# A change to a kernel

A Trainium2 kernel in Tile. Each change is traced through the code before it is run; then its result is given, and at the end why.

## The inputs

From the reference program:

~~~python
kernel_name = 'mk_sandwich_d1_jaxref_r4_343e3b'
_drawn_inputs = setup_inputs
def setup_inputs(seed: int=0):
    np.random.seed(seed)
    _w = jnp.asarray
    def _L0_attn_setup():
        import jax, jax.numpy as jnp
        import numpy as np
        H = 16
        G = 4
        THETA = 10000.0
        def _rope(x, cos, sin):
            x0 = x[..., ::2]
            x1 = x[..., 1::2]
            r0 = x0 * cos - x1 * sin
            r1 = x0 * sin + x1 * cos
            return jnp.stack([r0, r1], axis=-1).reshape(x.shape)
        key = jax.random.key(seed)
        ks = jax.random.split(key, 5)
        B, S, D = (2, 512, 256)
        return {'x': jax.random.normal(ks[0], (B, S, D), jnp.float32), 'Wq': jax.random.normal(ks[1], (D, D), jnp.float32) * 0.02, 'Wk': jax.random.normal(ks[2], (D, D // G), jnp.float32) * 0.02, 'Wv': jax.random.normal(ks[3], (D, D // G), jnp.float32) * 0.02, 'Wo': jax.random.normal(ks[4], (D, D), jnp.float32) * 0.02}
    _L0_attn_in = _L0_attn_setup()
    def _L0_ffn_setup():
        import jax, jax.numpy as jnp
        import numpy as np
        THRESH_FACTOR = 0.7
        def ternary_quantize(w):
            delta = THRESH_FACTOR * jnp.mean(jnp.abs(w))
            return jnp.where(w > delta, 1.0, jnp.where(w < -delta, -1.0, 0.0)).astype(w.dtype)
        key = jax.random.key(seed)
        k1, k2, k3 = jax.random.split(key, 3)
        B, S, D_IN, D_OUT = (8, 1024, 256, 256)
        inp = {'input': jax.random.normal(k1, (B, S, D_IN), dtype=jnp.float32), 'weight': jax.random.normal(k2, (D_OUT, D_IN), dtype=jnp.float32) * (1.0 / np.sqrt(D_IN)), 'alpha': jnp.ones((1,), dtype=jnp.float32), 'bias': jax.random.normal(k3, (D_OUT,), dtype=jnp.float32) * (1.0 / np.sqrt(D_IN))}
        return inp
    _L0_ffn_in = _L0_ffn_setup()
    _d = {'L0_attn_x': _L0_attn_in['x'], 'L0_attn_Wq': _L0_attn_in['Wq'], 'L0_attn_Wk': _L0_attn_in['Wk'], 'L0_attn_Wv': _L0_attn_in['Wv'], 'L0_attn_Wo': _L0_attn_in['Wo'], 'L0_ffn_weight': _L0_ffn_in['weight'], 'L0_ffn_alpha': _L0_ffn_in['alpha'], 'L0_ffn_bias': _L0_ffn_in['bias']}
    _x0 = _d['L0_attn_x']
    _d['L0_attn_x'] = jax.random.normal(jax.random.fold_in(jax.random.key(seed), 1), (8, 1024, 256), dtype=_x0.dtype)
    del _x0
    return _d
def setup_inputs(seed=0):
    import zlib
    import numpy as np
    out = dict(_drawn_inputs(seed))
    spreads = {}
    factors = {'L0_attn_Wq': 3.738, 'L0_attn_Wk': 3.697, 'L0_ffn_bias': 8.0}
    for name, (base, spread) in spreads.items():
        noise = np.random.default_rng([zlib.crc32(name.encode()), seed]).standard_normal(out[name].shape)
        drawn = base * np.exp(spread * noise) if base else spread * noise
        out[name] = jnp.asarray(drawn.astype(out[name].dtype))
    for name, factor in factors.items():
        out[name] = (out[name] * factor).astype(out[name].dtype)
    return out
~~~

## The kernel

This version passes the check below.

~~~python
from contextlib import ExitStack
import concourse.bass as bass
import concourse.tile as tile
from concourse import mybir
from concourse.masks import make_identity
from concourse._compat import with_exitstack
F32 = mybir.dt.float32
F32R = mybir.dt.float32r
AF = mybir.ActivationFunctionType
ALU = mybir.AluOpType
AX = mybir.AxisListType
PSUM = bass.MemoryType.PSUM
DRAM = bass.MemoryType.DRAM
P = 128
H = 16
HKV = 4
G = H // HKV
HD = 16
UT = 4
UQ = UT * P
EPS = 1e-5
THRESH_FACTOR = 0.7
@with_exitstack
def kernel_body(
    ctx: ExitStack,
    tc: tile.TileContext,
    x: bass.AP,
    w_q: bass.AP,
    w_k: bass.AP,
    w_v: bass.AP,
    w_o: bass.AP,
    ffn_w: bass.AP,
    alpha: bass.AP,
    bias: bass.AP,
    cos: bass.AP,
    sin: bass.AP,
    out: bass.AP,
):
    nc = tc.nc
    B, S, D = x.shape
    DK = HKV * HD
    ROT = D + DK
    QKV = ROT + DK
    ND = D // P
    NK = S // P
    UPB = S // UQ
    NU = B * UPB
    NROW = 3 * HD
    const = ctx.enter_context(tc.tile_pool(name="const", bufs=1))
    xp = ctx.enter_context(tc.tile_pool(name="xp", bufs=2))
    small = ctx.enter_context(tc.tile_pool(name="small", bufs=4))
    work = ctx.enter_context(tc.tile_pool(name="work", bufs=2))
    qkp = ctx.enter_context(tc.tile_pool(name="qkp", bufs=1))
    ep = ctx.enter_context(tc.tile_pool(name="ep", bufs=4))
    avp = ctx.enter_context(tc.tile_pool(name="avp", bufs=5))
    tailp = ctx.enter_context(tc.tile_pool(name="tailp", bufs=1))
    dram = ctx.enter_context(tc.tile_pool(name="dram", bufs=3, space=DRAM))
    ps_mx = ctx.enter_context(tc.tile_pool(name="ps_mx", bufs=2, space=PSUM))
    ps_e = ctx.enter_context(tc.tile_pool(name="ps_e", bufs=3, space=PSUM))
    ps_av = ctx.enter_context(tc.tile_pool(name="ps_av", bufs=1, space=PSUM))
    def load_x(u, tag, bufs):
        b, half = divmod(u, UPB)
        t = xp.tile([P, UT, D], F32, tag=tag, name=f"{tag}_{u}", bufs=bufs)
        nc.sync.dma_start(
            out=t, in_=x[b, half * UQ : (half + 1) * UQ, :].rearrange("(t p) d -> p t d", p=P)
        )
        return t
    x_sb = {0: load_x(0, "x", 2)}
    ident = const.tile([P, P], F32, name="ident")
    make_identity(nc, ident)
    mhalf = const.tile([P, 2], F32, name="mhalf")
    nc.gpsimd.memset(mhalf, -0.5)
    fill = const.tile([32, 2, P], F32, name="fill")
    for i, value in enumerate((0.0, -1.0)):
        nc.gpsimd.memset(fill[:, i, :], value)
    ident_r = const.tile([P, P], F32R, name="ident_r")
    nc.vector.tensor_copy(ident_r, ident)
    wqkv = tailp.tile([P, ND, QKV], F32, tag="hl0", name="wqkv")
    for src, lo, n in ((w_q, 0, D), (w_k, D, DK), (w_v, ROT, DK)):
        nc.sync.dma_start(
            out=wqkv[:, :, lo : lo + n], in_=src.rearrange("(c p) n -> p c n", p=P)
        )
    cos_sb = const.tile([P, NK, ROT // 2], F32, name="cos_sb")
    sin_sb = const.tile([P, NK, ROT], F32, name="sin_sb")
    fill_d = dram.tile([2, 32 * P], F32, tag="fill", name="fill_d", bufs=1)
    for half in range(UPB):
        ts = slice(half * UT, (half + 1) * UT)
        nc.sync.dma_start(out=cos_sb[:, ts, :], in_=cos[:, ts, :])
        nc.sync.dma_start(out=sin_sb[:, ts, :], in_=sin[:, ts, :])
        if half == 0:
            nc.sync.dma_start(out=fill_d.rearrange("i (p c) -> p i c", p=32), in_=fill)
            x_sb[1] = load_x(1, "x", 2)
    wo = tailp.tile([P, ND, D], F32, tag="hl1", name="wo")
    nc.sync.dma_start(out=wo, in_=w_o.rearrange("(c p) n -> p c n", p=P))
    bias_bc = const.tile([P, D], F32, name="bias_bc")
    nc.sync.dma_start(out=bias_bc, in_=bias.partition_broadcast(P))
    alpha_bc = const.tile([P, 1], F32, name="alpha_bc")
    nc.sync.dma_start(out=alpha_bc, in_=alpha.partition_broadcast(P))
    k_st, v_aug, q_st = [], [], []
    for i in range(2):
        q_st.append(const.tile([P, G, 2, UQ], F32R, name=f"q_st{i}"))
    for i in range(3):
        k_st.append(const.tile([P, 2, S], F32R, name=f"k_st{i}"))
        v_aug.append(const.tile([P, NK, HKV, 32], F32, name=f"v_aug{i}"))
    def fill_rows(st, value, lo, n):
        width = st.shape[1] * st.shape[2] * (st.shape[3] if len(st.shape) > 3 else 1)
        for a in range(2):
            dst = st[64 * a + lo : 64 * a + lo + n].bitcast(F32)
            nc.sync.dma_start(
                out=dst.rearrange("p j c t -> p (j c t)" if len(st.shape) > 3 else "p c t -> p (c t)"),
                in_=fill_d[value : value + 1, 0:width].to_broadcast([n, width]),
            )
    def fill_constant_parts(i):
        fill_rows(k_st[i], 1, NROW, 64 - NROW)
        nc.gpsimd.memset(v_aug[i], 1.0)
        if i == 1:
            fill_rows(q_st[i], 0, NROW, 64 - NROW)
    def split(eng, hi, lo, src):
        if eng is nc.vector:
            nc.scalar.copy(hi, src)
        else:
            eng.tensor_scalar(hi, src, 1.0, 0.0, ALU.mult, ALU.add)
        eng.tensor_tensor(lo, src, hi.bitcast(F32), ALU.subtract)
    def split_weights(w, name):
        parts = [const.tile(list(w.shape), F32R, name=name + l) for l in "hl"]
        split(nc.vector, parts[0], parts[1], w)
        return parts
    spare = [1]
    def psum(shape, name, dtype=F32):
        if spare[0]:
            spare[0] += 1
            if spare[0] % 5 < 2:
                return ps_mx.tile(shape, dtype, tag="sm", name=name)
        return ps_e.tile(shape, dtype, tag="se", name=name)
    wt = const.tile([P, ND, D], F32R, name="wt")
    def prepare_ffn_weight():
        ones = work.tile([P, P], F32, tag="qt", name="ones")
        nc.gpsimd.memset(ones, 1.0)
        fw = tailp.tile([P, ND, D], F32, tag="a0", name="fw")
        nc.sync.dma_start(out=fw, in_=ffn_w.rearrange("(c p) d -> p c d", p=P))
        part = small.tile([P, 1], F32, tag="part", name="part")
        nc.vector.tensor_reduce(part, fw, AX.XY, ALU.add, apply_absolute_value=True)
        tot = psum([P, 1], "tot")
        nc.tensor.matmul(tot, ones, part, start=True, stop=True)
        delta = small.tile([P, 2], F32, tag="delta", name="delta")
        nc.vector.tensor_scalar(
            delta[:, 0:1], tot, 1.0 / (D * D), THRESH_FACTOR, ALU.mult, ALU.mult
        )
        nc.vector.tensor_scalar(delta[:, 1:2], delta[:, 0:1], -1.0, None, ALU.mult)
        up = tailp.tile([P, ND, D], F32, tag="a1", name="up")
        down = tailp.tile([P, ND, D], F32, tag="x10", name="down")
        nc.vector.tensor_scalar(up, fw, delta[:, 0:1], None, ALU.is_gt)
        nc.vector.tensor_scalar(down, fw, delta[:, 1:2], None, ALU.is_lt)
        nc.vector.tensor_tensor(up, up, down, ALU.subtract)
        pt = psum([P, ND, D], "pt_w")
        for oc in range(ND):
            for dc in range(ND):
                nc.tensor.transpose(
                    pt[:, dc, oc * P : (oc + 1) * P], up[:, oc, dc * P : (dc + 1) * P], ident
                )
        nc.vector.tensor_copy(wt, pt)
    def ln_stats(src):
        mv = small.tile([P, 2, 2], F32, tag="mv", name="mv")
        for t in range(2):
            st = small.tile([P, 6], F32, tag="bnst", name="bnst")
            nc.vector.bn_stats(st, src[:, t, :])
            nc.vector.bn_aggr(mv[:, t, :], st)
        sc = small.tile([P, 2, 2], F32, tag="lnsc", name="lnsc")
        nc.gpsimd.tensor_scalar(sc[:, 1, :], mv[:, :, 1], EPS, 1.0, ALU.add, ALU.mult)
        nc.gpsimd.tensor_tensor(sc[:, 1, :], sc[:, 1, :], mhalf, ALU.pow)
        nc.gpsimd.tensor_scalar(sc[:, 0, :], mv[:, :, 0], -1.0, 0.0, ALU.mult, ALU.add)
        return sc
    def ln_apply(eng, dst, src, sc):
        for t in range(2):
            eng.tensor_scalar(
                dst[:, t, :],
                src[:, t, :],
                sc[:, 0, t : t + 1],
                sc[:, 1, t : t + 1],
                ALU.add,
                ALU.mult,
            )
    def transposed(src, tag, name):
        pt = psum([P, 2, ND, P], f"pt_{name}", F32R)
        for t in range(2):
            for c in range(ND):
                nc.tensor.transpose(pt[:, t, c, :], src[:, t, c * P : (c + 1) * P], ident_r)
        dst = work.tile([P, 2, ND, P], F32R, tag=tag, name=name)
        nc.scalar.copy(dst, pt.bitcast(F32))
        return dst
    TERMS = ((0, 0), (0, 1), (1, 0))
    def product(out, xt, t, w, terms=TERMS):
        steps = [(i, j, c) for i, j in terms for c in range(ND)]
        for k, (i, j, c) in enumerate(steps):
            nc.tensor.matmul(
                out, xt[i][:, t, c, :], w[j][:, c, :], start=(k == 0), stop=(k == len(steps) - 1)
            )
    dq = {}
    class Project:
        def __init__(self, u, ln_eng, eng):
            self.u, self.eng = u, eng
            self.b, self.half = divmod(u, UPB)
            self.xs, self.xt = [], {}
            if u != 1:
                xn_all = qkp.tile([P, UT, D], F32, tag="xn", name=f"xn_{u}")
                xs_all = qkp.tile([P, 2, UT, D], F32R, tag="hl", name=f"xs_{u}")
            for p in range(2):
                ts = slice(2 * p, 2 * p + 2)
                if u != 1:
                    xn, xs = xn_all[:, ts, :], xs_all[:, :, ts, :]
                else:
                    xn = tailp.tile([P, 2, D], F32, tag=f"xn{p}", name=f"xn_{u}_{p}")
                    xs = ep.tile([P, 2, 2, D], F32R, tag="e", name=f"xs_{u}_{p}")
                xin = x_sb[u][:, ts, :]
                ln_apply(ln_eng, xn, xin, ln_stats(xin))
                split(ln_eng, xs[:, 0], xs[:, 1], xn)
                self.xs.append(xs)
        def x(self, p, l):
            self.xt[p, l] = transposed(self.xs[p][:, l], f"xt{l}", f"xt{l}_{self.u}_{p}")
        def p(self, t):
            u, ts, eng = self.u, self.half * UT + t, self.eng
            if t == 0:
                self.rot = qkp.tile([P, UT, ROT], F32, tag="xn", name=f"rot_{u}")
            pq = psum([P, QKV], f"pq_{u}_{t}")
            product(pq, [self.xt[t // 2, l] for l in range(2)], t % 2, wqkv_s)
            nc.scalar.copy(
                v_aug[self.b % 3][:, ts, :, 0:HD],
                pq[:, ROT:].rearrange("p (r d) -> p r d", d=HD),
            )
            qk = pq[:, :ROT]
            if eng is not nc.vector:
                qk = work.tile([P, ROT], F32, tag="qk", name=f"qk_{u}_{t}")
                nc.scalar.copy(qk, pq[:, :ROT])
            rot = self.rot[:, t, :]
            eng.tensor_tensor(
                rot.rearrange("p (i e) -> p i e", e=2),
                qk.rearrange("p (i e) -> p i e", e=2),
                cos_sb[:, ts, :].unsqueeze(2).to_broadcast([P, ROT // 2, 2]),
                ALU.mult,
            )
            t2 = work.tile([P, ROT], F32, tag="t2", name=f"t2_{u}_{t}")
            eng.tensor_tensor(t2[:, 0::2], qk[:, 1::2], sin_sb[:, ts, 0::2], ALU.mult)
            eng.tensor_tensor(t2[:, 1::2], qk[:, 0::2], sin_sb[:, ts, 1::2], ALU.mult)
            eng.tensor_tensor(rot, rot, t2, ALU.add)
        def split(self, dst, pt, name):
            if self.eng is not nc.vector:
                qt = work.tile([P, UQ], F32, tag="qt", name=name)[: pt.shape[0]]
                if len(pt.shape) == 3:
                    qt = qt.rearrange("p (c k) -> p c k", c=ND)
                nc.scalar.copy(qt, pt)
                pt = qt
            split(self.eng, dst[:, 0], dst[:, 1], pt)
        def q(self, p):
            u = self.u
            if p == 0:
                self.hl = qkp.tile([P, 2, 3, UQ], F32R, tag="hl", name=f"hl_{u}")
            pt = psum([P, ND, 2 * P], f"ptq_{u}_{p}")
            for c in range(ND):
                for t in range(2):
                    nc.tensor.transpose(
                        pt[:, c, t * P : (t + 1) * P],
                        self.rot[:, 2 * p + t, c * P : (c + 1) * P],
                        ident,
                    )
            tok = slice(2 * p * P, 2 * (p + 1) * P)
            self.split(self.hl[:, :, 0:ND, tok], pt, f"qt_{u}_{p}")
        def k(self):
            u = self.u
            pt = psum([DK, UQ], f"ptk_{u}")
            for t in range(UT):
                nc.tensor.transpose(pt[:, t * P : (t + 1) * P], self.rot[:, t, D:ROT], ident)
            self.split(self.hl[:DK, :, ND, :], pt, f"kt_{u}")
            if u > 0:
                self.k_over_dram()
        def k_over_dram(self):
            u = self.u
            dk = dram.tile([2, DK, UQ], F32, tag="dk", name=f"dk_{u}")
            nc.sync.dma_start(
                out=dk.rearrange("l p t -> p l t"), in_=self.hl[:DK, :, ND, :].bitcast(F32)
            )
            dq[u] = dram.tile([2, P, ND, UQ], F32, tag="dq", name=f"dq_{u}")
            nc.sync.dma_start(
                out=dq[u].rearrange("l p c t -> p l c t"), in_=self.hl[:, :, 0:ND, :].bitcast(F32)
            )
            keys = slice(self.half * UQ, (self.half + 1) * UQ)
            src = dk.rearrange("l (r a d) t -> a l d r t", a=2, d=HD)
            for a in range(2):
                for band, l in enumerate((0, 0, 1)):
                    row = 64 * a + HD * band
                    nc.sync.dma_start(
                        out=k_st[self.b % 3][row : row + HD, :, keys].bitcast(F32), in_=src[a, l]
                    )
    def stack_first(pr):
        sel = ep.tile([P, 2, G, P], F32R, tag="e", name="sel")
        nc.vector.memset(sel.bitcast(F32), 0.0)
        rows = sel.rearrange("p l j (a b d) -> p l j a b d", a=2, d=HD)
        eye = ident.rearrange("p (a j d) -> p j a d", a=2, d=HD)
        for j in range(G):
            nc.vector.tensor_copy(
                rows[:, 0, j, :, 0:3:2, :],
                eye[:, j].unsqueeze(2).to_broadcast([P, 2, 2, HD]),
            )
            nc.vector.tensor_copy(rows[:, 1, j, :, 1, :], eye[:, j])
        selk = ep.tile([DK, 2, 2, P], F32R, tag="e", name="selk")
        nc.vector.memset(selk.bitcast(F32), 0.0)
        rows = selk.rearrange("p l r (a b d) -> p l r a b d", a=2, d=HD)
        eye = ident[:DK, :DK].rearrange("p (r a d) -> p r a d", a=2, d=HD)
        for r in range(2):
            nc.vector.tensor_copy(
                rows[:, 0, r, :, 0:2, :], eye[:, r].unsqueeze(2).to_broadcast([DK, 2, 2, HD])
            )
            nc.vector.tensor_copy(rows[:, 1, r, :, 2, :], eye[:, r])
        return sel, selk
    def pick_rows(pr, sels):
        sel, selk = sels
        def picked(weights, parts, name):
            ps = psum([P, UQ], name)
            for l in range(2):
                nc.tensor.matmul(ps, weights[l], parts[l], start=(l == 0), stop=(l == 1))
            return ps
        for r in range(2):
            ps = picked(
                [selk[:, l, r, :] for l in range(2)],
                [pr.hl[:DK, l, ND, :] for l in range(2)],
                f"pk_{r}",
            )
            for a in range(2):
                rows = slice(64 * a, 64 * a + NROW)
                (nc.vector.tensor_copy, nc.scalar.copy)[a](k_st[0][rows, r, 0:UQ], ps[rows])
        for j in range(G):
            for c in range(ND):
                ps = picked(
                    [sel[:, l, j, :] for l in range(2)],
                    [pr.hl[:, l, c, :] for l in range(2)],
                    f"pq_{j}_{c}",
                )
                (nc.vector.tensor_copy, nc.scalar.copy)[c](q_st[0][:, j, c, :], ps)
    def stack_queries(u):
        for a in range(2):
            for band, l in enumerate((0, 1, 0)):
                row = 64 * a + HD * band
                nc.sync.dma_start(
                    out=q_st[u % 2][row : row + HD].bitcast(F32),
                    in_=dq[u][l, 64 * a : 64 * a + 64].rearrange("(j d) c t -> d j c t", d=HD),
                )
        if u > 1:
            fill_rows(q_st[u % 2], 0, NROW, 2)
    mx = {}
    def max_step(k):
        if k < 2 * NK:
            q, m = divmod(k, UT)
            return q % 2, q // 2 * UT + m
        return divmod(k, NK)
    def max_half(k, r2):
        i, m = max_step(k)
        u, j = divmod(i, G)
        ch, t = divmod(m, UT)
        ks = k_st[(u // UPB) % 3]
        if m == 0 and r2 == 0:
            mx[i] = small.tile([P, 2, UT, 2, 2], F32, tag="mx", name=f"mx_{i}")
        sc = ps_mx.tile([P, 2, 512], F32, tag="sm", name=f"sm_{i}_{m}_{r2}")
        for a in range(2):
            rows = slice(64 * a, 64 * a + 64)
            nc.tensor.matmul(
                sc[:, a, :],
                q_st[u % 2][rows, j, r2, t * P : (t + 1) * P],
                ks[rows, r2, ch * 512 : (ch + 1) * 512],
                start=True,
                stop=True,
            )
        nc.vector.tensor_reduce(mx[i][:, ch, t, :, r2], sc, AX.X, ALU.max)
    mhl = {}
    def shift_split(i):
        m = mx.pop(i)
        mc = small.tile([P, UT, 2, 2], F32, tag="mc", name=f"mc_{i}")
        nc.vector.tensor_tensor(mc, m[:, 0], m[:, 1], ALU.max)
        hl = mhl[i] = small.tile([P, UT, 2, 2, 2], F32R, tag="mhl", name=f"mhl_{i}")
        nc.vector.tensor_copy(hl[:, :, :, 0, :], mc)
        nc.vector.tensor_tensor(
            hl[:, :, :, 1, :], mc, hl[:, :, :, 0, :].bitcast(F32), ALU.subtract
        )
    def shift_rows(i):
        u, j = divmod(i, G)
        hl = mhl.pop(i)
        pm = psum([8, UQ], f"pm_{i}", F32R)
        for t in range(UT):
            nc.tensor.transpose(
                pm[:, t * P : (t + 1) * P],
                hl[:, t].rearrange("p a l r -> p (a l r)"),
                ident_r,
            )
        mh = work.tile([8, UQ], F32, tag="mh", name=f"mh_{i}")
        nc.scalar.copy(mh, pm.bitcast(F32))
        for a in range(2):
            for l in range(2):
                row, src = 64 * a + NROW + l, 4 * a + 2 * l
                nc.sync.dma_start(
                    out=q_st[u % 2][row : row + 1, j, :, :].bitcast(F32), in_=mh[src : src + 2, :]
                )
    es, av_ps, av_sb = {}, {}, {}
    def exp_half(n, r2):
        i, kt = divmod(n, NK)
        u, j = divmod(i, G)
        ks = k_st[(u // UPB) % 3]
        e = es[n, r2] = ep.tile([P, 2, 512], F32, tag="e", name=f"e_{i}_{kt}_{r2}")
        for a in range(2):
            rows = slice(64 * a, 64 * a + 64)
            sc = ps_e.tile([P, 512], F32, tag="se", name=f"se_{i}_{kt}_{r2}_{a}")
            nc.tensor.matmul(
                sc,
                ks[rows, r2, kt * P : (kt + 1) * P],
                q_st[u % 2][rows, j, r2, :],
                start=True,
                stop=True,
            )
            nc.scalar.activation(e[:, a, :], sc, AF.Exp, scale=1.0 / D**0.5)
    def av_step(n):
        i, kt = divmod(n, NK)
        u, j = divmod(i, G)
        va = v_aug[(u // UPB) % 3]
        if kt == 0:
            av_ps[0] = ps_av.tile([P, UQ], F32, tag="av", name=f"av_{i}")
        e = [es.pop((n, r2)) for r2 in range(2)]
        for r in (1, 2, 3, 0):
            nc.tensor.matmul(
                av_ps[0][32 * r : 32 * r + 32, :],
                va[:, kt, r, :],
                e[r // 2][:, r % 2, :],
                start=(kt == 0),
                stop=(kt == NK - 1),
            )
        if kt == NK - 1:
            a = avp.tile([P, UQ], F32, tag="avsb", name=f"avsb_{i}")
            nc.scalar.copy(a, av_ps[0])
            av_sb[u, j] = a
    class Tail:
        def __init__(self, u, eng):
            self.u, self.eng = u, eng
            self.xr = load_x(u, "xr", 1)
            self.on, self.hl, self.xt, self.x1 = {}, {}, {}, {}
        def n(self, t):
            u, p = self.u, t // 2
            pt = psum([P, G, HKV, 32], f"po_{u}_{t}")
            for j in range(G):
                nc.tensor.transpose(
                    pt[:, j].rearrange("p r d -> p (r d)"),
                    av_sb[u, j][:, t * P : (t + 1) * P],
                    ident,
                )
            rec = small.tile([P, G, HKV], F32, tag="rec", name=f"rec_{u}_{t}")
            nc.vector.reciprocal(rec, pt[:, :, :, HD])
            if t % 2 == 0:
                self.on[p] = tailp.tile([P, 2, D], F32, tag=f"xn{p}", name=f"on_{u}_{p}")
            nc.vector.tensor_tensor(
                self.on[p][:, t % 2, :].rearrange("p (r j d) -> p j r d", r=HKV, d=HD),
                pt[:, :, :, 0:HD],
                rec.unsqueeze(3).to_broadcast([P, G, HKV, HD]),
                ALU.mult,
            )
            if t % 2:
                self.split(p, self.on[p])
        def split(self, p, src):
            hl = tailp.tile([P, 2, 2, D], F32R, tag=f"hl{p}", name=f"hl_{self.u}_{p}")
            split(self.eng, hl[:, 0], hl[:, 1], src)
            self.hl[p] = hl
        def o(self, p, l):
            self.xt[p, l] = transposed(self.hl[p][:, l], f"ot{l}", f"ot{l}_{self.u}_{p}")
        x = o
        def w(self, p):
            u, eng, ts = self.u, self.eng, slice(2 * p, 2 * p + 2)
            pa = psum([P, 2, D], f"pa_{u}_{p}")
            for t in range(2):
                product(pa[:, t, :], [self.xt[p, l] for l in range(2)], t, wo_s)
            a = tailp.tile([P, 2, D], F32, tag=f"a{p}", name=f"a_{u}_{p}")
            nc.scalar.copy(a, pa)
            ln_apply(eng, a, a, ln_stats(a))
            x1 = self.x1[p] = tailp.tile([P, 2, D], F32, tag=f"x1{p}", name=f"x1_{u}_{p}")
            eng.tensor_tensor(x1, a, self.xr[:, ts, :], ALU.add)
            xn = tailp.tile([P, 2, D], F32, tag=f"xn{p}", name=f"xn_{u}_{p}")
            ln_apply(eng, xn, x1, ln_stats(x1))
            self.split(p, xn)
        def f(self, p):
            u, eng = self.u, self.eng
            pf = psum([P, 2, D], f"pf_{u}_{p}")
            for t in range(2):
                product(
                    pf[:, t, :], [self.xt[p, l] for l in range(2)], t, [wt], ((0, 0), (1, 0))
                )
            f = tailp.tile([P, 2, D], F32, tag=f"a{p}", name=f"f_{u}_{p}")
            nc.scalar.activation(f, pf, AF.Identity, scale=alpha_bc)
            eng.tensor_tensor(f, f, bias_bc.unsqueeze(1).to_broadcast([P, 2, D]), ALU.add)
            ln_apply(eng, f, f, ln_stats(f))
            eng.tensor_tensor(self.x1[p], self.x1[p], f, ALU.add)
            b, half = divmod(u, UPB)
            lo = half * UQ + 2 * p * P
            nc.sync.dma_start(
                out=out[b, lo : lo + 2 * P, :].rearrange("(t p) d -> p t d", p=P), in_=self.x1[p]
            )
    LEAD = 13
    SPU = G * NK
    NSTEP = NU * SPU
    todo = {}
    def at(step, f, *args):
        assert step >= -LEAD
        todo.setdefault(step, []).append((f, args))
    projects, tails = {}, {}
    def begin_project(u, ln_eng=nc.gpsimd, eng=nc.gpsimd):
        projects[u] = Project(u, ln_eng, eng)
    def begin_tail(u, eng=nc.gpsimd):
        tails[u] = Tail(u, eng)
    def part(of, u, name, *args):
        getattr(of[u], name)(*args)
    wo_s = []
    def prepare_weights():
        wo_s.extend(split_weights(wo, "wo"))
        prepare_ffn_weight()
    def load(u):
        x_sb[u] = load_x(u, "x", 2)
    P_PARTS = (
        (13, "x", 0, 0), (14, "x", 0, 1), (18, "x", 1, 0), (22, "x", 1, 1), (23, "p", 0),
        (24, "p", 1), (25, "p", 2), (26, "p", 3), (29, "q", 0), (30, "q", 1), (32, "k"),
    )
    T_PARTS = (
        (2, "n", 0), (3, "n", 1), (4, "n", 2), (5, "n", 3), (6, "o", 0, 0), (7, "o", 0, 1),
        (8, "w", 0), (9, "o", 1, 0), (10, "o", 1, 1), (11, "w", 1), (15, "x", 0, 0),
        (16, "x", 0, 1), (17, "f", 0), (19, "x", 1, 0), (20, "x", 1, 1), (21, "f", 1),
    )
    for k, (_, *p) in enumerate(P_PARTS):
        at(-LEAD + k // 2, part, projects, 1, *p)
        at((-3, -3, -2, -2, -1, -1, -1, -1, 2, 3, 4)[k], part, projects, 2, *p)
    at(-LEAD + 6, stack_queries, 1)
    at(-LEAD + 6, begin_project, 2)
    at(-LEAD + 6, prepare_weights)
    at(-LEAD + 9, fill_constant_parts, 1)
    at(-LEAD + 9, fill_constant_parts, 2)
    for u in range(3, NU):
        start = SPU * (u - 3)
        at(start - 3, load, u)
        at(start + 5, begin_project, u)
        for k, *p in P_PARTS:
            at(start + k, part, projects, u, *p)
    for u in range(2, NU):
        at(SPU * (u - 1) + 1, stack_queries, u)
    for u in range(NU - 1):
        start = SPU * (u + 1)
        at(start + 1, begin_tail, u)
        for k, *p in T_PARTS:
            at(start + k, part, tails, u, *p)
    with tc.manual_schedule(engines={mybir.EngineType.PE}):
        begin_project(0, nc.vector, nc.vector)
        wqkv_s = split_weights(wqkv, "wqkv")
        fill_constant_parts(0)
        for _, *p in P_PARTS[:8]:
            part(projects, 0, *p)
        begin_project(1, nc.vector)
        sels = stack_first(projects[0])
        for _, *p in P_PARTS[8:]:
            part(projects, 0, *p)
        pick_rows(projects[0], sels)
        load(2)
        spare[0] = 0
        due = {}
        for n in range(-LEAD, NSTEP + 1):
            k = n + LEAD
            for r2 in range(2):
                if 0 <= n < NSTEP:
                    exp_half(n, r2)
                if k < NSTEP:
                    max_half(k, r2)
                if r2 == 0 and n > 0:
                    av_step(n - 1)
            if k < NSTEP:
                i, m = max_step(k)
                if m == NK - 1:
                    shift_split(i)
                    due[k + (2 if i else 1)] = i
            if k in due:
                shift_rows(due.pop(k))
            for f, args in todo.pop(n, ()):
                f(*args)
        assert not todo and not due
        spare[0] = 1
        begin_tail(NU - 1, nc.vector)
        for _, *p in T_PARTS:
            part(tails, NU - 1, *p)
def _tables(S, D, DK):
    import numpy as np
    inv = np.float32(1.0) / np.float32(10000.0) ** (
        np.arange(0, D, 2, dtype=np.float32) / np.float32(D)
    )
    ang = np.arange(S, dtype=np.float32)[:, None] * inv[None, :]
    ang = np.concatenate([ang] + [ang[:, : HD // 2]] * (DK // HD), axis=1)
    c, s = np.cos(ang), np.sin(ang)
    sin = np.stack([-s, s], axis=-1).reshape(S, D + DK)
    return [
        np.ascontiguousarray(a.reshape(S // P, P, -1).transpose(1, 0, 2)).astype(np.float32)
        for a in (c, sin)
    ]
_INS = [
    "L0_attn_x",
    "L0_attn_Wq",
    "L0_attn_Wk",
    "L0_attn_Wv",
    "L0_attn_Wo",
    "L0_ffn_weight",
    "L0_ffn_alpha",
    "L0_ffn_bias",
]
def kernel(**inputs):
    import numpy as np
    import concourse.bacc as bacc
    from concourse.bass_utils import run_bass_kernel_spmd
    nc = bacc.Bacc("TRN2", target_bir_lowering=False, num_devices=1)
    given = {name: np.ascontiguousarray(inputs[name]) for name in _INS}
    shape = given["L0_attn_x"].shape
    cos, sin = _tables(shape[1], shape[2], given["L0_attn_Wk"].shape[1])
    given["rope_cos"], given["rope_sin"] = cos, sin
    arrays, args = {}, []
    for name, a in given.items():
        arrays[f"in_{name}"] = a
        args.append(
            nc.dram_tensor(
                f"in_{name}", a.shape, mybir.dt.from_np(a.dtype), kind="ExternalInput"
            ).ap()
        )
    args.append(nc.dram_tensor("out_x", shape, F32, kind="ExternalOutput").ap())
    with tile.TileContext(nc, schedule_with_timeline_sim=True) as tc:
        kernel_body(tc, *args)
    r = run_bass_kernel_spmd(nc, [arrays], core_ids=[0])
    return r.results[0]["out_x"]
~~~

## The check

Each version is built for the chip and then run in the instruction-level simulator with its race detector on. The run must end, and the outputs must be finite and agree with the reference within bounds. A version can fail by a data race, a semaphore race, a deadlock, NaN or inf, wrong values, a read of memory that it has not written, or a refusal by the build. The simulator fills memory that was never written with NaN and refuses most reads of bytes that still belong to an earlier tile. Tile gives a tile its slot at its first write; tiles of one tag take their slots in the order in which the code first writes them, while other ready work may be reordered; a deadlock over slots is found when the kernel is built. The race detector takes semaphore waits and drains, with what follows from them, as order. Queue order serves between TensorE's matmuls and transposes, except in the row-tile case below; on another engine it does not order a compute instruction's write after an earlier compute instruction's read, whatever the distance. It also counts as data races, when nothing orders them, two engines on one PSUM bank and 32-partition quadrant, reads included; two matmuls from different row tiles of one tiling mode into one bank and quadrant; and two Pool instructions in which different Q7 cores both read or both write the same 16 partitions, the cores being counted from each operand's start partition. A wait on an engine's compute instruction covers its earlier compute instructions. Most reads of SBUF or PSUM bytes last written under another tensor's name are refused, padding included.

## Change 1, to the kernel above

~~~diff
--- before.py
+++ after.py
@@ -61,9 +61,9 @@
     def load_x(u, tag, bufs):
         b, half = divmod(u, UPB)
         t = xp.tile([P, UT, D], F32, tag=tag, name=f"{tag}_{u}", bufs=bufs)
-        nc.sync.dma_start(
-            out=t, in_=x[b, half * UQ : (half + 1) * UQ, :].rearrange("(t p) d -> p t d", p=P)
-        )
+        src = x[b, half * UQ : (half + 1) * UQ, :].rearrange("(t p) d -> p t d", p=P)
+        for ts in (slice(0, 2), slice(2, 4)) if u == 0 else (slice(0, 4),):
+            nc.sync.dma_start(out=t[:, ts, :], in_=src[:, ts, :])
         return t
     x_sb = {0: load_x(0, "x", 2)}
     ident = const.tile([P, P], F32, name="ident")
@@ -198,23 +198,28 @@
     dq = {}
     class Project:
         def __init__(self, u, ln_eng, eng):
-            self.u, self.eng = u, eng
+            self.u, self.ln_eng, self.eng = u, ln_eng, eng
             self.b, self.half = divmod(u, UPB)
-            self.xs, self.xt = [], {}
+            self.xt, self.sc = {}, {}
             if u != 1:
-                xn_all = qkp.tile([P, UT, D], F32, tag="xn", name=f"xn_{u}")
-                xs_all = qkp.tile([P, 2, UT, D], F32R, tag="hl", name=f"xs_{u}")
-            for p in range(2):
-                ts = slice(2 * p, 2 * p + 2)
-                if u != 1:
-                    xn, xs = xn_all[:, ts, :], xs_all[:, :, ts, :]
-                else:
-                    xn = tailp.tile([P, 2, D], F32, tag=f"xn{p}", name=f"xn_{u}_{p}")
-                    xs = ep.tile([P, 2, 2, D], F32R, tag="e", name=f"xs_{u}_{p}")
-                xin = x_sb[u][:, ts, :]
-                ln_apply(ln_eng, xn, xin, ln_stats(xin))
-                split(ln_eng, xs[:, 0], xs[:, 1], xn)
-                self.xs.append(xs)
+                xn = qkp.tile([P, UT, D], F32, tag="xn", name=f"xn_{u}")
+                xs = qkp.tile([P, 2, UT, D], F32R, tag="hl", name=f"xs_{u}")
+                self.xn = [xn[:, 2 * p : 2 * p + 2, :] for p in range(2)]
+                self.xs = [xs[:, :, 2 * p : 2 * p + 2, :] for p in range(2)]
+            else:
+                self.xn = [
+                    tailp.tile([P, 2, D], F32, tag=f"xn{p}", name=f"xn_{u}_{p}") for p in range(2)
+                ]
+                self.xs = [
+                    ep.tile([P, 2, 2, D], F32R, tag="e", name=f"xs_{u}_{p}") for p in range(2)
+                ]
+        def stats(self, p):
+            self.sc[p] = ln_stats(x_sb[self.u][:, 2 * p : 2 * p + 2, :])
+        def norm(self, p):
+            xin = x_sb[self.u][:, 2 * p : 2 * p + 2, :]
+            ln_apply(self.ln_eng, self.xn[p], xin, self.sc[p])
+        def split_x(self, p):
+            split(self.ln_eng, self.xs[p][:, 0], self.xs[p][:, 1], self.xn[p])
         def x(self, p, l):
             self.xt[p, l] = transposed(self.xs[p][:, l], f"xt{l}", f"xt{l}_{self.u}_{p}")
         def p(self, t):
@@ -290,7 +295,7 @@
                     nc.sync.dma_start(
                         out=k_st[self.b % 3][row : row + HD, :, keys].bitcast(F32), in_=src[a, l]
                     )
-    def stack_first(pr):
+    def row_pickers():
         sel = ep.tile([P, 2, G, P], F32R, tag="e", name="sel")
         nc.vector.memset(sel.bitcast(F32), 0.0)
         rows = sel.rearrange("p l j (a b d) -> p l j a b d", a=2, d=HD)
@@ -311,30 +316,31 @@
             )
             nc.vector.tensor_copy(rows[:, 1, r, :, 2, :], eye[:, r])
         return sel, selk
-    def pick_rows(pr, sels):
-        sel, selk = sels
-        def picked(weights, parts, name):
+    class PickRows:
+        def __init__(self, pr, sels):
+            self.pr, (self.sel, self.selk) = pr, sels
+        def picked(self, weights, parts, name):
             ps = psum([P, UQ], name)
             for l in range(2):
                 nc.tensor.matmul(ps, weights[l], parts[l], start=(l == 0), stop=(l == 1))
             return ps
-        for r in range(2):
-            ps = picked(
-                [selk[:, l, r, :] for l in range(2)],
-                [pr.hl[:DK, l, ND, :] for l in range(2)],
+        def k(self, r):
+            ps = self.picked(
+                [self.selk[:, l, r, :] for l in range(2)],
+                [self.pr.hl[:DK, l, ND, :] for l in range(2)],
                 f"pk_{r}",
             )
             for a in range(2):
                 rows = slice(64 * a, 64 * a + NROW)
                 (nc.vector.tensor_copy, nc.scalar.copy)[a](k_st[0][rows, r, 0:UQ], ps[rows])
-        for j in range(G):
-            for c in range(ND):
-                ps = picked(
-                    [sel[:, l, j, :] for l in range(2)],
-                    [pr.hl[:, l, c, :] for l in range(2)],
-                    f"pq_{j}_{c}",
-                )
-                (nc.vector.tensor_copy, nc.scalar.copy)[c](q_st[0][:, j, c, :], ps)
+        def q(self, j, c):
+            ps = self.picked(
+                [self.sel[:, l, j, :] for l in range(2)],
+                [self.pr.hl[:, l, c, :] for l in range(2)],
+                f"pqs_{j}_{c}",
+            )
+            copy = nc.vector.tensor_copy if j < 1 and c == 0 else nc.scalar.copy
+            copy(q_st[0][:, j, c, :], ps)
     def stack_queries(u):
         for a in range(2):
             for band, l in enumerate((0, 1, 0)):
@@ -505,7 +511,11 @@
         todo.setdefault(step, []).append((f, args))
     projects, tails = {}, {}
     def begin_project(u, ln_eng=nc.gpsimd, eng=nc.gpsimd):
-        projects[u] = Project(u, ln_eng, eng)
+        pr = projects[u] = Project(u, ln_eng, eng)
+        for p in range(2):
+            pr.stats(p)
+            pr.norm(p)
+            pr.split_x(p)
     def begin_tail(u, eng=nc.gpsimd):
         tails[u] = Tail(u, eng)
     def part(of, u, name, *args):
@@ -525,14 +535,20 @@
         (8, "w", 0), (9, "o", 1, 0), (10, "o", 1, 1), (11, "w", 1), (15, "x", 0, 0),
         (16, "x", 0, 1), (17, "f", 0), (19, "x", 1, 0), (20, "x", 1, 1), (21, "f", 1),
     )
-    for k, (_, *p) in enumerate(P_PARTS):
-        at(-LEAD + k // 2, part, projects, 1, *p)
-        at((-3, -3, -2, -2, -1, -1, -1, -1, 2, 3, 4)[k], part, projects, 2, *p)
-    at(-LEAD + 6, stack_queries, 1)
-    at(-LEAD + 6, begin_project, 2)
-    at(-LEAD + 6, prepare_weights)
+    x_parts, p_parts = [p for _, *p in P_PARTS[:4]], [p for _, *p in P_PARTS[4:8]]
+    q_parts = [p for _, *p in P_PARTS[8:]]
+    first = lambda name, *args: getattr(picks[0], name)(*args)
+    for k, f in enumerate((("q", 1, 0), ("q", 1, 1), ("q", 2, 0), ("q", 2, 1), ("q", 3, 0), ("q", 3, 1))):
+        at(-LEAD + k // 2, first, *f)
+    for k, p in enumerate(p_parts[1:] + q_parts):
+        at(-LEAD + (0, 1, 2, 3, 3, 4)[k], part, projects, 1, *p)
+    at(-LEAD + 4, stack_queries, 1)
+    at(-LEAD + 5, begin_project, 2)
+    at(-LEAD + 7, prepare_weights)
     at(-LEAD + 9, fill_constant_parts, 1)
     at(-LEAD + 9, fill_constant_parts, 2)
+    for k, p in enumerate(x_parts + p_parts + q_parts):
+        at((-3, -3, -2, -2, -1, -1, -1, -1, 2, 3, 4)[k], part, projects, 2, *p)
     for u in range(3, NU):
         start = SPU * (u - 3)
         at(start - 3, load, u)
@@ -546,38 +562,70 @@
         at(start + 1, begin_tail, u)
         for k, *p in T_PARTS:
             at(start + k, part, tails, u, *p)
-    with tc.manual_schedule(engines={mybir.EngineType.PE}):
-        begin_project(0, nc.vector, nc.vector)
+    def step(n):
+        k = n + LEAD
+        for r2 in range(2):
+            if 0 <= n < NSTEP:
+                exp_half(n, r2)
+            if k < NSTEP:
+                max_half(k, r2)
+            if r2 == 0:
+                if k in due:
+                    shift_rows(due.pop(k))
+                for f, args in todo.pop(n, ()):
+                    f(*args)
+                if n > 0:
+                    av_step(n - 1)
+        if k < NSTEP:
+            i, m = max_step(k)
+            if m == NK - 1:
+                shift_split(i)
+                due[k + (3 if i else 1)] = i
+    E = mybir.EngineType
+    due, picks = {}, []
+    with tc.manual_schedule(engines={E.PE, E.DVE, E.Activation, E.Pool}):
+        sels = row_pickers()
+        first_two = projects[0], projects[1] = [
+            Project(u, nc.vector, e) for u, e in enumerate((nc.vector, nc.gpsimd))
+        ]
+        p0, p1 = first_two
+        for f in (p0.stats, p0.norm, p0.split_x):
+            for p in range(2):
+                f(p)
         wqkv_s = split_weights(wqkv, "wqkv")
         fill_constant_parts(0)
-        for _, *p in P_PARTS[:8]:
+        for p in x_parts:
             part(projects, 0, *p)
-        begin_project(1, nc.vector)
-        sels = stack_first(projects[0])
-        for _, *p in P_PARTS[8:]:
-            part(projects, 0, *p)
-        pick_rows(projects[0], sels)
+        p0.p(0)
+        p1.stats(0)
+        p1.stats(1)
+        p0.p(1)
+        p1.norm(0)
+        p1.norm(1)
+        p0.p(2)
+        p1.split_x(0)
+        p1.split_x(1)
+        p0.q(0)
+        p0.p(3)
+        p1.x(0, 0)
+        p1.x(0, 1)
+        p0.k()
+        p0.q(1)
+        p1.x(1, 0)
+        p1.x(1, 1)
+        picks.append(PickRows(p0, sels))
+        for r in range(2):
+            picks[0].k(r)
+        for c in range(ND):
+            picks[0].q(0, c)
+        p1.p(0)
         load(2)
         spare[0] = 0
-        due = {}
-        for n in range(-LEAD, NSTEP + 1):
-            k = n + LEAD
-            for r2 in range(2):
-                if 0 <= n < NSTEP:
-                    exp_half(n, r2)
-                if k < NSTEP:
-                    max_half(k, r2)
-                if r2 == 0 and n > 0:
-                    av_step(n - 1)
-            if k < NSTEP:
-                i, m = max_step(k)
-                if m == NK - 1:
-                    shift_split(i)
-                    due[k + (2 if i else 1)] = i
-            if k in due:
-                shift_rows(due.pop(k))
-            for f, args in todo.pop(n, ()):
-                f(*args)
+        for n in range(-LEAD, 0):
+            step(n)
+    with tc.manual_schedule(engines={E.PE}):
+        for n in range(0, NSTEP + 1):
+            step(n)
         assert not todo and not due
         spare[0] = 1
         begin_tail(NU - 1, nc.vector)
~~~

### Trace

1. The hunks in order.
- `load_x`: unit 0 is loaded by two DMAs into halves of one `x` (or `xr`) tile.
- `Project`: the constructor only names `xn` and `xs`; the work moves to `stats`, `norm` and `split_x`.
- `stack_first` becomes `row_pickers` (two `e` tiles).
- `pick_rows` becomes `PickRows.k` and `.q`; five or more `q_st[0]` copies move to ScalarE, and the names become `pqs_`.
- `begin_project` calls the new methods.
- The todo table moves unit 1's parts, six picks, `begin_project(2)` and `prepare_weights`.
- `step(n)`: `shift_rows` and todo work go before `av_step`, and the due offset goes from 2 to 3.
- The prologue runs under a four-engine manual order; the main loop keeps PE only.

2. `load_x`. `(slice(0, 2), slice(2, 4)) if u == 0 else (slice(0, 4),)` parses as one conditional. Do the halves cover t=0..3 of [128,4,256]? `t[:, 0:2]` and `t[:, 2:4]` do, with matching source slices. `Tail(0)` gets the same pair for `xr`. Every byte is written.

3. Python names. `first_two = projects[0], projects[1] = [...]` assigns the list, then unpacks it. `first` reads `picks` when called, and `picks.append(PickRows(p0, sels))` precedes `step(-13)`. `due` is bound before the first `step`. Inside `split_x`, `split(...)` skips class scope and reaches the free function. `at(-LEAD + k // 2, first, *f)` passes ("q", j, c). All of these resolve.

4. Tag `e`, 4 slots. First writes in order: sel, selk (`row_pickers`), xs_1_0, xs_1_1 (`p1.split_x`). The fifth is e_0_0_0 at n=0, which needs one of these four released. Sel's last reader is `q(3,1)` at -LEAD+2 = -11. The selk readers are in the prologue, and the xs_1 readers are `p1.x(...)`, also in the prologue. With DVE, ACT and Pool now in fixed order, would any write wait on a later reader? None does in this tag.

5. Tag `xn` of qkp, 1 slot: xn_0, rot_0, rot_1, xn_2. rot_0 is written in `p0.p(0)`, after both `p0.split_x`. rot_1 is first written in `p1.p(0)`; rot_0's readers `p0.q(0)`, `p0.k()` and `p0.q(1)` all come earlier. xn_2 is at -8; rot_1's readers `q` and `k` are at -10 and -9. Closed.

6. Tag `hl`, 1 slot: xs_0, hl_0, hl_1, xs_2. hl_0 starts at `p0.q(0)`, after the four `x_parts` of unit 0. hl_1 starts at `p1.q(0)`, step -LEAD+3 = -10. The picks read hl_0 until -11. xs_2 at -8 waits for the DMAs of `k_over_dram` from -9; those read finished data. The sync queue is not in the manual set, and none of these DMAs needs a result of `begin_project(2)`. No cycle.

7. Tags `xt0`/`xt1`, 2 slots each. Unit 0 holds pair 0 and pair 1. `p1.x(0,0)` needs pair 0 free: `p0.p(0)` and `p0.p(1)` precede it. `p1.x(1,0)` needs pair 1 free: `p0.p(2)` and `p0.p(3)` precede it. Unit 2 starts at -3; unit 1's `p(3)` is at -11. Closed.

8. `lnsc`, 4 slots: p0 twice and p1 twice. p0's are consumed in `norm` before `p1.stats(0)`, so four never block. `qt`, 2 slots: unit 1's two q, its k, then `ones` at -6; each is consumed within its own call. tailp `xn0`/`xn1`, `a0`, `a1` and `x10` have no earlier user still waiting, and `hl0` (wqkv) is read only by `split_weights`.

9. PSUM. `sm` takes 2 slots of 2 banks, `se` 3 and `av` 1: 8 banks, unchanged. Each `psum` tile is written and evacuated before the next request in code order, so a fixed order on four engines still drains. In `PickRows.k`, DVE reads partitions 0-47 and ACT 64-111: different quadrants of one bank, which the Trainium skill's page on PSUM says may be accessed together. `.q` has one reader.

10. Read before write in the picks. `.k(r)` reads `hl[:DK, l, ND, :]`, written by `p0.k()`. `.q(0,c)` needs all 512 tokens, written by `p0.q(0)` and `p0.q(1)`. `p0.q(0)` runs before `p0.p(3)`, but it transposes only rot tiles 0 and 1. `p0.k()` reads tiles 0..3 after `p0.p(3)`. All written.

11. The first maxima. k=0..3 give i=0, j=0: `q(0,0)` and `q(0,1)` are in the prologue. k=4 gives i=1, j=1: `q(1,*)` ran at k=0. Head 2 is needed at k=16 and was written at k=1. Rows 48..63 of q_st[0] are zeros from sel's zero columns. k=8 gives m=4, ch=1, which reads keys 512..1023 of `k_st[0]`; `p1.k` at k=4 stores them. k_st's rows 48..63 come from `fill_constant_parts(0)`.

12. Does `stack_queries(1)` find `dq[1]`? Both are at step -9, and `part(... "k")` is registered first. Its fill rows come at -4; q_st[1] is first read at k=32. v_aug[1] is memset at -4 and unit 2's `p` is at -1, so the ones columns precede the V columns.

13. Shift timing. i=0 ends at k=11, due 12; its first exp is at n=0, k=13. i=1 ends at k=15, due 18, exp at k=21. For i=2 these are 23, 26 and 29, and in general 8i+10 against 8i+13. The last is due at NSTEP+2, and the loop reaches k=NSTEP+13. Inside `step`, shift_rows(i) follows every max of i, so the zero rows held while the maxima were taken. Closed.

14. `av_step` after the todo work. At step n, e(n-1,0), e(n-1,1) and e(n,0) are live, and e(n,1) is the fourth: it fits. Could a tail part read av_sb too early? Unit u's last av is at step 32(u+1), and `n(0)` is at +2. The avp pool has 5 slots: the next unit's first is the fifth, at +8, and the sixth is at +16, after `n(3)` at +5. `stack_queries(u)` at 32(u-1)+1 follows unit u-2's last exp at 32(u-1)-1. v_aug slots are reused well after their last read.

15. Arithmetic. ScalarE copies into F32R replace VectorE copies of the same PSUM values; the old code used both engines. LN of unit 1 stays on VectorE and its rotation on Pool. Pool operands still start at partition 0, so the Q7 shares match.

16. What is left is the change from a four-engine manual order to PE only. Tile tracks dependencies by access, and no tile's release crosses backwards over the boundary (steps 4 to 8). No printed line contradicts that. The riskiest new access is hl_1 overwriting hl_0, closed by the picks finishing at -11 before `q` at -10. No fault was found, so the forecast is a pass, with some doubt about slots under the wider manual order.

Verdict before the run: it passes the check (chance of passing: 86 in 100).

### Result

The version passed the check.

## Why change 1 passed

A near version deadlocked:

~~~text
DeadlockException: Deadlock detected!
Tile xr_1_3267 (needed by I-3268, InstDMACopy from kernel.py::66) is waiting for a slot of tag 'xr' of pool 'xp' (bufs=1); all of that tag's slots are held by xr_0_1939.
Tile x_4_1795 (needed by I-1796, InstDMACopy from kernel.py::66) is waiting for a slot of tag 'x' of pool 'xp' (bufs=2); all of that tag's slots are held by x_2_390, x_3_671.
Tile hl_1_458 (needed by I-466, InstTensorScalarPtr from kernel.py::122) is waiting for a slot of tag 'hl' of pool 'qkp' (bufs=1); all of that tag's slots are held by hl_0_293.
[cut]
~~~

From that version to this one:

~~~diff
--- before.py
+++ after.py
@@ -540,10 +540,10 @@
     first = lambda name, *args: getattr(picks[0], name)(*args)
     for k, f in enumerate((("q", 1, 0), ("q", 1, 1), ("q", 2, 0), ("q", 2, 1), ("q", 3, 0), ("q", 3, 1))):
-        at(-LEAD + (0, 0, 3, 4, 5, 6)[k], first, *f)
+        at(-LEAD + k // 2, first, *f)
     for k, p in enumerate(p_parts[1:] + q_parts):
-        at(-LEAD + k // 2, part, projects, 1, *p)
-    at(-LEAD + 3, stack_queries, 1)
-    at(-LEAD + 4, begin_project, 2)
-    at(-LEAD + 6, prepare_weights)
+        at(-LEAD + (0, 1, 2, 3, 3, 4)[k], part, projects, 1, *p)
+    at(-LEAD + 4, stack_queries, 1)
+    at(-LEAD + 5, begin_project, 2)
+    at(-LEAD + 7, prepare_weights)
     at(-LEAD + 9, fill_constant_parts, 1)
     at(-LEAD + 9, fill_constant_parts, 2)
~~~

The rule comes from the message: `hl` has `bufs=1`, so `hl_1` needs every reader of `hl_0` finished. Under manual order, a reader of `hl_0` placed later behind an engine that is blocked on that slot never runs.

The picks read `self.pr.hl`, which is `hl_0`. Here they sit at `-LEAD + k // 2`, with `q(3,1)` at -11. Unit 1's `q(0)`, the first write of `hl_1`, is at -10. Every reader therefore precedes the write in all four fixed orders.

In the near version `(0, 0, 3, 4, 5, 6)` put the last four picks at -10 to -7, while `k // 2` put unit 1's `q(0)` at -12. The message shows I-466, a tensor-scalar instruction, waiting for `hl_0_293`.

The likely closing of the cycle is as follows. That Pool instruction blocks, so both `qt` slots stay held. ScalarE's copy for `k()` at -11 needs a third, and every later ScalarE pick copy queues behind it. `ptk_1` and three picks would need four `se` slots out of three, so the last reader of `hl_0` cannot run. The message is cut and does not print this part. The waits on `xr` and `x` probably follow from the stall.

On a chip. No chip run of this version is shown, and a pass in the simulator leaves that open.

The trace in hindsight. The forecast was right. Step 6, repeated in step 16, decided it: the picks end at -11 and `hl_1` begins at -10. The near run confirms that this was the riskiest place.

Step 1 is false in "five or more `q_st[0]` copies move to ScalarE". Four of the eight copies were on ScalarE before and seven are now, so three move.

The pass settles step 16's doubt about slots under the wider manual order. Step 9 argued from PSUM tiles alone that a fixed order drains; the near version keeps that PSUM pattern and still deadlocks, so the `hl` order of step 6 was needed as well. No step rested on left-out lines.

To carry over. When several engines are put in manual order and work is spread over steps, place every reader of a single-slot tile before the first write of the next tile of that tag. Check also that the blocked write would not stall an engine that a remaining reader needs.
